# A change to a kernel

A Trainium2 kernel in raw Bass. Each change is traced through the code before it is run; then its result is given, and at the end why.

## The inputs

The reference program's inputs, by name, type and shape:

~~~text
x: float32 [16, 56, 256]
ctx_1024: float32 [16, 1500, 128]
mask_BxS2_bf1: bool [16, 1500]
L0_xattn_Wq: float32 [256, 2048]
L0_xattn_Wk: float32 [128, 1024]
L0_xattn_Wv: float32 [128, 1024]
L0_xattn_Wo: float32 [2048, 256]
L0_ffn_factors: float32 [8, 256, 256]
L0_ffn_bias: float32 [256]
L1_xattn_Wq: float32 [256, 2048]
L1_xattn_Wk: float32 [128, 2048]
L1_xattn_Wv: float32 [128, 2048]
L1_xattn_Wo: float32 [2048, 256]
L1_xattn_gq: float32 [128]
L1_xattn_gk: float32 [128]
L1_ffn_w_router: float32 [256, 16]
L1_ffn_we1: float32 [16, 256, 128]
L1_ffn_we3: float32 [16, 256, 128]
L1_ffn_we2: float32 [16, 128, 256]
L1_ffn_ws1: float32 [256, 512]
L1_ffn_ws3: float32 [256, 512]
L1_ffn_ws2: float32 [512, 256]
~~~

## The kernel

This version passes the check below. Parts that the changes do not touch are left out, as marked.

~~~python
# ... lines 1 to 3 stand in the diff
from concourse import mybir
F32 = mybir.dt.float32
F32R = mybir.dt.float32r
BF16 = mybir.dt.bfloat16
U8 = mybir.dt.uint8
ALU = mybir.AluOpType
ACT = mybir.ActivationFunctionType
AX = mybir.AxisListType
B, QS, D = 16, 56, 256
S, C = 1500, 128
H, HD, G0 = 16, 128, 8
KT, NT = 125, 12
QW, HALF = H * QS, H * QS // 2
TT, NTT = 112, 8
KC = D // 128
RANK, E, HS = 8, 16, 512
# ... lines 20 to 22 left out
RMS_EPS = 1e-5
MASKED = 32768.0
SCALE = float(HD) ** -0.5
# ... lines 26 to 53 stand in the diff
    dve.wait_ge(s.ln_stats, NTT)
    for j in range(NTT):
        dve.bn_aggr(m.meanvar[:, j, :], m.stats[:, j, :]).then_inc(s.ln_aggr, 1)
    dve.wait_ge(s.ln_aggr, NTT)
    dve.tensor_scalar(m.vareps[:, :], m.meanvar[:, :, 1], LN_EPS, None, ALU.add).then_inc(s.ln_var, 1)
# ... lines 59 to 61 left out
    for j in range(NTT):
        dve.tensor_scalar(m.xn[:, j, :], m.x[:, j, :], m.meanvar[:, j, 0:1], m.rstd[:, j:j + 1],
                          ALU.subtract, ALU.mult).then_inc(s.xn, 1)
# ... lines 65 to 72 left out
class Banks:
    def __init__(self, jobs, sems, count=8):
        self.jobs, self.sems, self.count = jobs, sems, count
    def number(self, n):
        return sum(j[0] == self.jobs[n][0] for j in self.jobs[:n + 1])
# ... lines 78 to 80 left out
def before_attention(nc, m, a, tag, sem):
    s = semaphores(sem, tag, LN_SEMAPHORES + ["ld_x", "ld_mask", "ld_const", "ld_w0", "ld_w1", "const", "ready", "on_act", "on_dve", "xnT",
                 "fold", "w_hi", "g_hi", "mcount"])
    jobs = [("act", "fold", i) for i in range(8)]
# ... lines 85 to 89 left out
    with ExitStack() as ctx:
        sb = lambda n, sh, dt: ctx.enter_context(nc.sbuf_tensor(f"{tag}_{n}", sh, dt))
# ... lines 92 to 102 left out
        def _(sp):
            sp.dma_start(wqT[:, :, :], a.wqT0).then_inc(s.ld_w0, 16)
            sp.dma_start(wkT0[:, :, :], a.wkT0).then_inc(s.ld_w0, 16)
            sp.dma_start(m.x[:, :, :], a.x).then_inc(s.ld_x, 16)
            sp.dma_start(wkT1[:, :, :], a.wkT1).then_inc(s.ld_w1, 16)
            sp.dma_start(wk1[:, :], a.wk1).then_inc(s.ld_w1, 16)
# ... lines 109 to 115 stand in the diff
            act.wait_ge(s.ld_w1, 32)
            act.activation(m.norm_hi[:, DVE_G * 512:], wk1[:, :], ACT.Copy).then_inc(s.w_hi, 1)
            for n, (who, kind, i) in enumerate(jobs):
                bank = bk[n % 8]
                if kind == "fold":
                    act.wait_ge(s.ready, n + 1)
                    act.activation(fold[:, 2 * i:2 * i + 2, :, :], bank[:, :], ACT.Copy, scale=SCALE).then_inc(s.on_act, 1)
                elif kind == "gram":
                    act.wait_ge(s.ready, n + 1)
                    act.activation(m.norm_hi[:, 512 * i:512 * i + 512], bank[:, :], ACT.Copy).then_inc(s.g_hi, 1)
                elif kind == "turn":
                    act.wait_ge(s.ready, n + 1)
                    act.activation(m.xnT[:, i // 2, HALF * (i % 2):HALF * (i % 2) + HALF], bank[:, 0:HALF],
                                   ACT.Copy).then_inc(s.on_act, 1)
# ... lines 130 to 135 left out
        def _(dve):
# ... lines 137 to 150 left out
            for n, (who, kind, i) in enumerate(jobs):
# ... lines 152 to 155 left out
                if kind == "gram":
                    dve.wait_ge(s.g_hi, i + 1)
                    cols = slice(512 * i, 512 * i + 512)
# ... lines 159 to 167 left out
        def _(pe):
            for n, (who, kind, i) in enumerate(jobs):
# ... lines 170 to 185 left out
                elif kind == "valid":
                    pe.wait_ge(s.mcount, 2)
                    pe.wait_ge(s.const, 1)
# ... lines 189 to 195 stand in the diff
                        last = pe.transpose(bank[:, TT * c:TT * c + TT], m.xn[:, j, 128 * (i // 2):128 * (i // 2) + 128],
                                            m.ident[0:TT, 0:TT])
                else:
                    if i == 0:
                        pe.wait_ge(s.on_act, 12)
                    h, half = i // 2, i % 2
                    for kc in range(KC):
                        last = pe.matmul(bank[:, 0:HALF], fold[:, h, kc, :], m.xnT[:, kc, HALF * half:HALF * half + HALF],
# ... lines 204 to 225 stand in the diff
        psum = lambda n, sh: ctx.enter_context(nc.psum_tensor(f"{tag}_{n}", sh, F32))
        land = sb("land", [C, S], F32)
# ... lines 228 to 235 stand in the diff
        acc = sb("acc", [KT, QW], F32)
# ... lines 237 to 243 stand in the diff
        psO = psum("psO", [128, 2, 512])
        block = ctx.enter_context(nc.Block())
        def bank_of(kind, t, half):
            return slots[:, ORDER.index((kind, t, half)) % 3, :]
        def wait_bank(pe, b, kind, t, half):
            at = ORDER.index((kind, t, half)) - 3
# ... lines 250 to 312 stand in the diff
                else:
# ... lines 314 to 360 stand in the diff
                    pool.tensor_tensor(acc[:, :], P[0][:, :], P[1][:, :], ALU.add).then_inc(s.acc, 1)
# ... lines 362 to 478 stand in the diff
                pe.wait_ge(s.acc, (NT - 1) * (b + 1))
                wait_bank(pe, b + 1, "D", 0, 0)
                out = bank_of("D", 0, 0)
                for j in range(QBLK):
# ... lines 483 to 485 left out
            def spread(b):
                pe.wait_ge(s.inv, b + 1)
                for half in range(2):
# ... lines 489 to 514 stand in the diff
                else:
# ... lines 516 to 552 stand in the diff
    s = semaphores(sem, tag, [
        "ld_land", "ld_nat0", "ld_nat1", "ctx_hi", "ctx_lo", "q_hi", "q_lo", "scores", "scaled", "probs", "pv", "acc",
        "den", "inv", "spread", "o_raw", "o_done"])
    LAG, NP = 2, 3
    with ExitStack() as ctx:
        sb = lambda n, sh, dt: ctx.enter_context(nc.sbuf_tensor(f"{tag}_{n}", sh, dt))
        psum = lambda n, sh: ctx.enter_context(nc.psum_tensor(f"{tag}_{n}", sh, F32))
        land = sb("land", [C, S], F32)
        chi = [sb(f"chi{i}", [C, S], F32R) for i in range(2)]
        clo = [sb(f"clo{i}", [C, S], F32R) for i in range(2)]
        nat = [sb(f"nat{i}", [KT, NT, C], F32) for i in range(2)]
        qhi = [sb(f"qhi{i}", [C, QW], F32R) for i in range(2)]
        qlo = [sb(f"qlo{i}", [C, QW], F32R) for i in range(2)]
        scaled = [sb(f"scaled{i}", [KT, QW], F32) for i in range(2)]
        P = [sb(f"probs{i}", [KT, QW], F32) for i in range(NP)]
        acc = sb("acc", [KT, QW], F32)
        norm_banks = psum("norm", [128, 2, 512])
        slots = psum("slots", [128, 2, 2, 512])
        psO = psum("psO", [128, 2, 512])
        block = ctx.enter_context(nc.Block())
        @block.sync
        def _(sp):
            def load_land(b):
                need(sp, s.ctx_lo, b)
                sp.dma_start(land[:, :], a.ctxT[:, bass.ds(b, 1), :]).then_inc(s.ld_land, 16)
            def load_nat(b, par):
                need(sp, s.pv, NT * (b - 1))
                sp.dma_start(nat[par][:, :, :], a.ctxN[bass.ds(b, 1), :, :, :]).then_inc((s.ld_nat0, s.ld_nat1)[par], 16)
            def body(b, par, nxt, nxt2):
                if nxt:
                    load_nat(b + 1, 1 - par)
                if nxt2:
                    load_land(b + 2)
# ... lines 586 to 590 left out
        def _(act):
            def high_parts(b, par):
                act.wait_ge(s.ld_land, 16 * (b + 1))
                need(act, s.scores, NT * (b - 1))
                act.activation(chi[par][:, :], land[:, :], ACT.Copy).then_inc(s.ctx_hi, 1)
                act.activation(qhi[par][:, :], m.qs[:, bass.ds(b, 1), :, :].rearrange("p o h q -> p (o h q)"),
                               ACT.Copy).then_inc(s.q_hi, 1)
            def exp(b, par, t):
                need(act, s.pv, NT * b + t + 1 - NP)
                if t >= NP:
                    need(act, s.acc, (NT - 1) * b + max(1, t - NP))
                else:
                    need(act, s.acc, (NT - 1) * b + t + 1 - NP)
                act.wait_ge(s.scaled, NT * b + t + 1)
                act.activation(P[t % NP][:, :], scaled[t % 2][:, :], ACT.Exp).then_inc(s.probs, 1)
            def values_out(b):
                act.wait_ge(s.pv, NT * b + NT)
                dst = m.qs[:, bass.ds(b, 1), :, :].rearrange("p o (a h) q -> p (o a) (h q)", a=2)
                act.activation(dst, psO[:, :, 0:HALF], ACT.Copy).then_inc(s.o_raw, 1)
            def body(b, par, nxt, nxt2):
# ... lines 611 to 618 stand in the diff
            high_parts(1, 1)
            for t in range(LAG):
                exp(0, 0, t)
            batches(act, body)
        @block.gpsimd
        def _(pool):
            def low_parts(b, par):
                pool.wait_ge(s.ctx_hi, b + 1)
                pool.tensor_tensor(clo[par][:, :], land[:, :], chi[par][:, :].bitcast(F32), ALU.subtract).then_inc(s.ctx_lo, 1)
            def add(b, par, t):
                pool.wait_ge(s.probs, NT * b + t + 1)
                if t == 1:
                    need(pool, s.den, b)
                    pool.tensor_tensor(acc[:, :], P[0][:, :], P[1][:, :], ALU.add).then_inc(s.acc, 1)
                else:
                    pool.wait_ge(s.acc, (NT - 1) * b + t - 1)
                    pool.tensor_tensor(acc[:, :], acc[:, :], P[t % NP][:, :], ALU.add).then_inc(s.acc, 1)
            def body(b, par, nxt, nxt2):
                for t in range(NT):
                    if t > 0:
                        add(b, par, t)
                    if t == 0 and nxt:
                        low_parts(b + 1, 1 - par)
# ... lines 642 to 644 left out
        def _(dve):
            def scale_scores(b, par, t):
                dve.wait_ge(s.scores, NT * b + t + 1)
                need(dve, s.probs, NT * b + t - 1)
                src = slots[0:KT, t % 2, :, 0:HALF].rearrange("p a (h q) -> p a h q", q=QS)
                rk = m.rk[:, bass.ds(b, 1), t, :].rearrange("p o (a h) -> p (o a) h", a=2).unsqueeze(3)
                dve.tensor_tensor(scaled[t % 2][:, :].rearrange("p (a h q) -> p a h q", a=2, q=QS), src,
                                  rk.to_broadcast([KT, 2, H // 2, QS]), ALU.mult).then_inc(s.scaled, 1)
            def query_low(b, par):
                dve.wait_ge(s.q_hi, b + 1)
                dve.tensor_tensor(qlo[par][:, :], m.qs[:, bass.ds(b, 1), :, :].rearrange("p o h q -> p (o h q)"),
                                  qhi[par][:, :].bitcast(F32), ALU.subtract).then_inc(s.q_lo, 1)
            def invert(b):
                dve.wait_ge(s.den, b + 1)
                dve.reciprocal(m.inv[0:QBLK, :], norm_banks[0:QBLK, 0, 0:TT]).then_inc(s.inv, 1)
            def normalise(b):
                dve.wait_ge(s.o_raw, b + 1)
                o = m.qs[:, bass.ds(b, 1), :, :].rearrange("p o (a h) q -> p (o a) (h q)", a=2)
                dve.wait_ge(s.spread, 2 * b + 2)
                dve.tensor_tensor(o, norm_banks[:, :, 0:HALF], o, ALU.mult).then_inc(s.o_done, 1)
# ... lines 665 to 672 stand in the diff
                        normalise(b - 1)
                    if nxt and t == 6:
                        query_low(b + 1, 1 - par)
# ... lines 676 to 682 left out
        def _(pe):
            def scores_half(b, par, t, half):
                if half == 0:
                    if t == 0:
                        pe.wait_ge(s.ctx_lo, b + 1)
                        pe.wait_ge(s.q_lo, b + 1)
                    need(pe, s.scaled, NT * b + t - 1)
                keys = slice(KT * t, KT * t + KT)
                cols = slice(HALF * half, HALF * half + HALF)
# ... lines 692 to 697 left out
            def values_half(b, par, t, half):
                if half == 0:
                    pe.wait_ge(s.probs, NT * b + t + 1)
                    if t == 0:
                        pe.wait_ge((s.ld_nat0, s.ld_nat1)[par], 8 * (b - par) + 16)
                        need(pe, s.o_raw, b)
                cols = slice(HALF * half, HALF * half + HALF)
                last = pe.matmul(psO[:, half, 0:HALF], nat[par][:, t, :], P[t % NP][:, cols], start=t == 0, stop=t == NT - 1)
                if half == 1:
                    last.then_inc(s.pv, 1)
            def sums(b):
                pe.wait_ge(s.acc, (NT - 1) * (b + 1))
                need(pe, s.o_done, b)
                for j in range(QBLK):
                    last = pe.matmul(norm_banks[:, 0, 0:TT], m.row_of[0:KT, 127 - j:255 - j], acc[:, TT * j:TT * j + TT],
                                     start=j == 0, stop=j == QBLK - 1)
                last.then_inc(s.den, 1)
            def spread(b):
# ... lines 716 to 722 stand in the diff
                start = isinstance(b, int) and b == 0
                for t in range(NT):
# ... lines 725 to 732 stand in the diff
                        values_half(b, par, t, half)
            for t in range(LAG):
# ... lines 735 to 739 left out
def between_layers(nc, m, a, tag, sem):
# ... lines 741 to 744 left out
    jobs = [("act", "vo", i) for i in range(8)]
# ... lines 746 to 751 left out
    with ExitStack() as ctx:
        sb = lambda n, sh, dt: ctx.enter_context(nc.sbuf_tensor(f"{tag}_{n}", sh, dt))
# ... lines 754 to 760 left out
        bias = sb("bias", [TT, D], F32)
# ... lines 762 to 782 left out
        def _(act):
# ... lines 784 to 801 left out
            for n in range(NQ + 3):
# ... lines 803 to 806 left out
                if 1 <= n <= NQ:
                    act.wait_ge(s.ms, n)
                    need(act, s.rinv, n - 2)
                    act.activation(std[(n - 1) % 2][:, :], bk[4 + (n - 1) % 2][:, 0:HALF], ACT.Sqrt, bias=m.eps[:, 0:1],
                                   scale=1.0 / HD).then_inc(s.std, 1)
# ... lines 812 to 919 left out
    jobs = [("act", "vo", i) for i in range(8)]
# ... lines 921 to 926 left out
        sb = lambda n, sh, dt: ctx.enter_context(nc.sbuf_tensor(f"{tag}_{n}", sh, dt))
# ... lines 928 to 967 left out
            def body(e, par, more):
                need(sp, s.w_lo, e - 1)
                sp.dma_start(we[par][:, :], a.experts[bass.ds(e, 1), :, :]).then_inc((s.ld_e0, s.ld_e1)[par], 16)
# ... lines 971 to 1000 left out
            def body(e, par, more):
                if more:
                    weights_high(e + 1, 1 - par)
                for half in range(2):
                    act.wait_ge(s.h1, 2 * e + half + 1)
                    need(act, s.hid, 2 * e + half - 1)
                    act.activation(silu[half][:, :], bk[half][:, 0:HALF], ACT.Silu).then_inc(s.silu, 1)
                    cols = slice(HALF * half, HALF * half + HALF)
                    need(act, s.y, 4 * (e - 1))
                    act.wait_ge(s.hid, 2 * e + half + 1)
                    act.activation(hhi[par][:, cols], hid[par][:, cols], ACT.Copy).then_inc(s.h_hi, 1)
# ... lines 1012 to 1016 left out
            def body(e, par, more):
                need(pool, s.y, 4 * (e - 1))
                pool.wait_ge(s.w_hi, e + 1)
                pool.tensor_tensor(wlo[par][:, :], we[par][:, :], whi[par][:, :].bitcast(F32), ALU.subtract).then_inc(s.w_lo, 1)
# ... lines 1021 to 1153 left out
def build(nc, a, out):
    with ExitStack() as ctx:
        sb = lambda n, sh, dt: ctx.enter_context(nc.sbuf_tensor(n, sh, dt))
        sem = lambda n: ctx.enter_context(nc.semaphore(n))
        m = Buffers()
        m.qs = sb("qs", [128, B, H, QS], F32)
        m.rk = sb("rk", [KT, B, NT, H], F32)
# ... lines 1161 to 1167 stand in the diff
            with ExitStack() as inner:
                add = lambda n, sh: inner.enter_context(nc.sbuf_tensor(f"{args[0]}_{n}", sh, F32))
                if run is before_attention:
# ... lines 1171 to 1188 left out
def kernel(**inputs):
# ... lines 1190 to 1202 left out
    side = lambda w: w.reshape(-1, 2, 128, 128).transpose(0, 2, 1, 3).reshape(-1, 128, 256)
    arrays = {
        "x": c(i["x"].reshape(8, 112, 256).transpose(1, 0, 2)),
        "ctxT": c(ctx.transpose(2, 0, 1)),
        "ctxN": c(ctx.reshape(16, 12, 125, 128).transpose(0, 2, 1, 3)),
# ... lines 1208 to 1214 stand in the diff
        "factors": c(i["L0_ffn_factors"].reshape(8, 2, 128, 256).transpose(2, 1, 0, 3)),
        "bias": i["L0_ffn_bias"].reshape(1, 256),
        "wq1": chunks(i["L1_xattn_Wq"]), "wkT1": heads(i["L1_xattn_Wk"], 16), "wvT1": heads(i["L1_xattn_Wv"], 16),
# ... lines 1218 to 1231 left out
~~~

## The check

Each version is built for the chip and then run in the instruction-level simulator with its race detector on. The run must end, and the outputs must be finite and agree with the reference within bounds. A version can fail by a data race, a semaphore race, a deadlock, NaN or inf, wrong values, a read of memory that it has not written, or a refusal by the build. The simulator fills memory that was never written with NaN and refuses most reads of bytes that still belong to an earlier tile.

## Change 1, to the kernel above

~~~diff
--- before.py
+++ after.py
@@ -1,3 +1,5 @@
+import collections
+import itertools
 from collections import namedtuple
 from contextlib import ExitStack
 import concourse.bass as bass
@@ -26,28 +28,37 @@
 QBLK = 8
 NG = 4
 DVE_G = 3
-STEPS = ["MMMMMM", "MMMMMMM", "MMMMMMA", "MMMMMA", "NATNTN"] + ["NNNANN"] * 5 + ["NANNAN"] * 2
-SIDE = "".join(STEPS)
-NSIDE = len(SIDE)
-STEP_AT = [sum(len(x) for x in STEPS[:t]) for t in range(NT + 1)]
-PLACES = {kind: [k for k in range(NSIDE) if SIDE[k] == kind] for kind in "MTNA"}
-SIDE_V = sum(x != "A" for x in SIDE)
-SIDE_A = SIDE.count("A")
+NPROD, LAG_N, NLOW = 4, 2, 4
+NBLK = NT * DVE_G
+Job = namedtuple("Job", "kind b i")
+STEPS = ["MNMANM", "MNMANMN"] + ["NMNAMNM"] * 4 + ["NNMANMN"] * 3 + ["NTANTNN", "NANNA", ""]
+JOBS, STEP_JOBS = [], {}
+def plan():
+    made = collections.Counter()
+    def add(kind, b):
+        JOBS.append(Job(kind, b, made[kind, b]))
+        made[kind, b] += 1
+        return len(JOBS) - 1
+    STEP_JOBS[-1, 0] = [add(kind, 0) for kind in "M" * (2 * NT) + "TT"]
+    for b in range(B):
+        for t in range(NT):
+            STEP_JOBS[b, t] = [add(kind, b + 1 if kind in "MT" else b) for kind in STEPS[t] if kind in "NA" or b + 1 < B]
+    assert all(made[kind, b] == n for b in range(B) for kind, n in zip("MTNA", (2 * NT, 2, NBLK, NT)))
+plan()
+COUNTS = {kinds: list(itertools.accumulate(job.kind in kinds for job in JOBS)) for kinds in ("A", "N", "MTN")}
+def number(n, kinds):
+    return COUNTS[kinds][n]
+def job_at(kind, b, i):
+    return JOBS.index(Job(kind, b, i))
+def last_of(b, kinds):
+    return max(n for t in range(NT) for n in STEP_JOBS.get((b, t), []) if JOBS[n].kind in kinds) if b >= 0 else 2 * NT - 1
 ORDER = [("S", 0, 0), ("S", 0, 1), ("S", 1, 0), ("S", 1, 1), ("D", 0, 0), ("E", 0, 0), ("E", 0, 1)]
 ORDER += [("S", t, half) for t in range(2, NT) for half in range(2)]
 assert len(ORDER) % 3 == 0
-NBLK = NT * DVE_G
-assert (SIDE.count("M"), SIDE.count("T"), SIDE.count("N"), SIDE_A) == (2 * NT, 2, NBLK, NT)
 def need(eng, sem, value):
     if isinstance(value, int) and value <= 0:
         return
     eng.wait_ge(sem, value)
-def side_number(k):
-    return SIDE[:k].count(SIDE[k])
-def side_done(s, batch, k):
-    if SIDE[k] == "A":
-        return s.side_act, SIDE_A * batch + SIDE[:k + 1].count("A")
-    return s.side_dve, SIDE_V * batch + sum(x != "A" for x in SIDE[:k + 1])
 def layer_norm_vector(dve, m, s):
     for j in range(NTT):
         dve.bn_stats(m.stats[:, j, :], m.x[:, j, :]).then_inc(s.ln_stats, 1)
@@ -109,7 +120,6 @@
             sp.dma_start(masku[:, :, :], a.mask_cols).then_inc(s.ld_mask, 16)
             sp.dma_start(m.ident[:, :], a.ident).then_inc(s.ld_const, 16)
             sp.dma_start(m.row_of[:, :], a.row_of).then_inc(s.ld_const, 16)
-            sp.dma_start(m.pick[:, :, :], a.pick).then_inc(s.ld_const, 16)
         @block.scalar
         def _(act):
             layer_norm_scalar(act, m, s)
@@ -189,7 +199,7 @@
                     last = pe.matmul(bank[:, 0:B], m.ones[0:KT, :], msum[:, :], start=True, stop=True)
                 elif kind == "turn":
                     if i == 0:
-                        pe.wait_ge(s.ld_const, 48)
+                        pe.wait_ge(s.ld_const, 32)
                         pe.wait_ge(s.xn, NTT)
                     for c in range(4):
                         j = 4 * (i % 2) + c
@@ -204,22 +214,17 @@
                                          start=kc == 0, stop=kc == KC - 1)
                 last.then_inc(s.ready, 1)
 def batches(eng, body):
-    body(0, 0, True, True)
-    body(1, 1, True, True)
-    with eng.Fori(1, B // 2 - 1) as i:
-        body(2 * i, 0, True, True)
-        body(2 * i + 1, 1, True, True)
-    body(B - 2, 0, True, False)
-    body(B - 1, 1, False, False)
-def tile_ahead(lag, b, par, t, nxt):
+    for b in range(B):
+        body(b, b % 2, b + 1 < B, b + 2 < B)
+def tile_ahead(lag, b, t):
     if t + lag < NT:
-        return [(b, par, t + lag)]
-    return [(b + 1, 1 - par, t + lag - NT)] if nxt else []
+        return [(b, t + lag)]
+    return [(b + 1, t + lag - NT)] if b + 1 < B else []
 def first_attention(nc, m, a, tag, sem):
     s = semaphores(sem, tag, [
         "ld_land", "ld_nat0", "ld_nat1", "ctx_hi", "ctx_lo", "q_hi", "q_lo", "nat_hi", "xq", "shift",
         "scores", "probs", "pv", "acc", "den", "inv", "spread", "o_raw", "o_done",
-        "side_pe", "side_dve", "side_act", "ksum", "rk_pre", "act_passed", "dve_passed"])
+        "side_pe", "side_dve", "side_act", "half_sum", "ksum", "rk_pre"])
     NP = 3
     with ExitStack() as ctx:
         sb = lambda n, sh, dt: ctx.enter_context(nc.sbuf_tensor(f"{tag}_{n}", sh, dt))
@@ -228,8 +233,7 @@
         chi = [sb(f"chi{i}", [C, S], F32R) for i in range(2)]
         clo = [sb(f"clo{i}", [C, S], F32R) for i in range(2)]
         nat = [sb(f"nat{i}", [KT, NT, C], F32) for i in range(2)]
-        nhi = sb("nhi", [KT, NT, C], F32R)
-        xq = sb("xq", [KT, NT, C], F32)
+        xq = sb("xq", [KT, NT, C], F32R)
         qhi = [sb(f"qhi{i}", [C, QW], F32R) for i in range(2)]
         qlo = [sb(f"qlo{i}", [C, QW], F32R) for i in range(2)]
         P = [sb(f"probs{i}", [KT, QW], F32) for i in range(NP)]
@@ -237,7 +241,7 @@
         top = sb("top", [KT, QW], F32)
         negmax = sb("negmax", [TT, QBLK], F32)
         shift = [sb(f"shift{i}", [TT, QW], F32R) for i in range(2)]
-        prod = [sb(f"prod{i}", [KT, 4, C], F32) for i in range(2)]
+        prod = [sb(f"prod{i}", [KT, 4, C], F32) for i in range(NPROD)]
         msq = sb("msq", [KT, NT, H], F32)
         side = [psum(f"side{i}", [128, 512]) for i in range(3)]
         slots = psum("slots", [128, 3, 512])
@@ -250,63 +254,66 @@
             while True:
                 if at < 0:
                     b, at = b - 1, at + len(ORDER)
-                if isinstance(b, int) and b < 0:
+                if b < 0:
                     return
                 kind, t, half = ORDER[at]
-                if kind == "S" and isinstance(b, int) and b == B:
-                    at -= 3
-                    continue
-                if kind == "S":
-                    return need(pe, s.probs, 2 * (NT * b + t) + half + 1)
-                if not (isinstance(b, int) and b == 0):
-                    return pe.wait_ge(*((s.inv, b) if kind == "D" else (s.o_done, 2 * b - 1 + half)))
+                if kind == "S" and b < B:
+                    return pe.wait_ge(s.probs, 2 * (NT * b + t) + half + 1)
+                if kind == "D" and b > 0:
+                    return pe.wait_ge(s.inv, b)
+                if kind == "E" and b > 0:
+                    return pe.wait_ge(s.o_done, 2 * b - 1 + half)
                 at -= 3
+        def side_done(eng, n):
+            if JOBS[n].kind == "A":
+                eng.wait_ge(s.side_act, number(n, "A"))
+            else:
+                eng.wait_ge(s.side_dve, number(n, "MTN"))
         @block.sync
         def _(sp):
             def load_land(b):
-                need(sp, s.ctx_lo, b)
-                sp.dma_start(land[:, :], a.ctxT[:, bass.ds(b, 1), :]).then_inc(s.ld_land, 16)
-            def load_nat(b, par):
+                need(sp, s.ctx_lo, NLOW * b)
+                sp.dma_start(land[:, :], a.ctxT[:, b, :]).then_inc(s.ld_land, 16)
+            def load_nat(b):
                 need(sp, s.pv, NT * (b - 1))
-                sp.dma_start(nat[par][:, :, :], a.ctxN[bass.ds(b, 1), :, :, :]).then_inc((s.ld_nat0, s.ld_nat1)[par], 16)
-            def body(b, par, nxt, nxt2):
-                if nxt:
-                    load_nat(b + 1, 1 - par)
-                if nxt2:
-                    load_land(b + 2)
+                need(sp, s.xq, b - 1)
+                sp.dma_start(nat[b % 2][:, :, :], a.ctxN[b, :, :, :]).then_inc((s.ld_nat0, s.ld_nat1)[b % 2], 16)
             load_land(0)
-            load_nat(0, 0)
+            load_nat(0)
             load_land(1)
-            batches(sp, body)
+            for b in range(1, B):
+                load_nat(b)
+                if b + 1 < B:
+                    load_land(b + 1)
         @block.scalar
         def _(act):
-            def high_parts(b, par):
+            def high_parts(b):
                 act.wait_ge(s.ld_land, 16 * (b + 1))
-                need(act, s.scores, 2 * NT * (b - 1))
-                act.activation(chi[par][:, :], land[:, :], ACT.Copy).then_inc(s.ctx_hi, 1)
-                act.activation(qhi[par][:, :], m.qs[:, bass.ds(b, 1), :, :].rearrange("p o h q -> p (o h q)"),
-                               ACT.Copy).then_inc(s.q_hi, 1)
-            def nat_high(b, par):
-                act.wait_ge((s.ld_nat0, s.ld_nat1)[par], 8 * (b - par) + 16)
-                need(act, s.xq, b)
-                act.activation(nhi[:, :, :], nat[par][:, :, :], ACT.Copy).then_inc(s.nat_hi, 1)
-            def norms(b, par, k):
-                t = side_number(k)
-                act.wait_ge(s.side_pe, NSIDE * b + k + 1)
+                if b >= 2:
+                    act.wait_ge(s.scores, 2 * NT * (b - 1))
+                    act.wait_ge(s.side_pe, last_of(b - 2, "NA") + 1)
+                act.activation(chi[b % 2][:, :], land[:, :], ACT.Copy).then_inc(s.ctx_hi, 1)
+                act.activation(qhi[b % 2][:, :], m.qs[:, b, :, :].rearrange("p h q -> p (h q)"), ACT.Copy).then_inc(s.q_hi, 1)
+            def nat_high(b):
+                act.wait_ge((s.ld_nat0, s.ld_nat1)[b % 2], 16 * (b // 2) + 16)
+                if b > 0:
+                    act.wait_ge(s.side_dve, number(last_of(b - 1, "N"), "MTN"))
+                act.activation(xq[:, :, :], nat[b % 2][:, :, :], ACT.Copy).then_inc(s.nat_hi, 1)
+            def norms(n):
+                b, t = JOBS[n].b, JOBS[n].i
+                act.wait_ge(s.side_pe, n + 1)
                 if t == 0:
                     need(act, s.rk_pre, b)
-                bank = side[k % 3]
+                bank = side[n % 3]
                 for c in range(4):
                     sq = bank[0:KT, 128 * c:128 * c + 128]
                     last = act.activation(sq, sq, ACT.Square, accum_out=msq[:, t, 12 + c:13 + c])
                 last.then_inc(s.side_act, 1)
             def norms_out(b):
                 act.wait_ge(s.ksum, NBLK * (b + 1))
-                act.wait_ge(s.side_act, SIDE_A * (b + 1))
-                act.sem_inc(s.act_passed, 1)
-                act.activation(m.rk[:, bass.ds(b, 1), :, :].rearrange("p o t h -> p (o t) h"), msq[:, :, :], ACT.Copy,
-                               bias=RMS_EPS, scale=1.0 / HD).then_inc(s.rk_pre, 1)
-            def exp(b, par, t):
+                act.wait_ge(s.side_act, NT * (b + 1))
+                act.activation(m.rk[:, b, :, :], msq[:, :, :], ACT.Copy, bias=RMS_EPS, scale=1.0 / HD).then_inc(s.rk_pre, 1)
+            def exp(b, t):
                 need(act, s.pv, NT * b + t + 1 - NP)
                 if t >= NP:
                     need(act, s.acc, (NT - 1) * b + max(1, t - NP))
@@ -314,47 +321,43 @@
                     need(act, s.acc, (NT - 1) * b + t + 1 - NP)
                 for i in range(2):
                     act.wait_ge(s.scores, 2 * (NT * b + t) + i + 1)
-                    act.sem_inc(s.act_passed, 1)
-                    bias = m.mask_bias[:, bass.ds(b, 1), t].rearrange("p o -> p o")
                     act.activation(P[t % NP][:, HALF * i:HALF * i + HALF], bank_of("S", t, i)[0:KT, 0:HALF], ACT.Exp,
-                                   bias=bias).then_inc(s.probs, 1)
+                                   bias=m.mask_bias[:, b, t:t + 1]).then_inc(s.probs, 1)
             def values_out(b):
                 act.wait_ge(s.pv, NT * b + NT)
-                dst = m.qs[:, bass.ds(b, 1), :, :].rearrange("p o (a h) q -> p (o a) (h q)", a=2)
-                act.activation(dst, psO[:, :, 0:HALF], ACT.Copy, scale=m.valid[:, bass.ds(b, 1)]).then_inc(s.o_raw, 1)
-            def body(b, par, nxt, nxt2):
+                dst = m.qs[:, b, :, :].rearrange("p (a h) q -> p a (h q)", a=2)
+                act.activation(dst, psO[:, :, 0:HALF], ACT.Copy, scale=m.valid[:, b:b + 1]).then_inc(s.o_raw, 1)
+            high_parts(0)
+            nat_high(0)
+            high_parts(1)
+            exp(0, 0)
+            for b in range(B):
                 for t in range(NT):
-                    if t == NT - 1 and nxt2:
-                        high_parts(b + 2, par)
-                    for tile in tile_ahead(1, b, par, t, nxt):
+                    if t == NT - 1 and b + 2 < B:
+                        high_parts(b + 2)
+                    for tile in tile_ahead(1, b, t):
                         exp(*tile)
-                    if t == 0:
-                        norms_out(b)
-                    if nxt and t == 1:
-                        nat_high(b + 1, 1 - par)
-                    if nxt:
-                        for k in range(STEP_AT[t], STEP_AT[t + 1]):
-                            if SIDE[k] == "A":
-                                norms(b + 1, 1 - par, k)
+                    for n in STEP_JOBS[b, t]:
+                        if JOBS[n].kind == "A":
+                            norms(n)
                 values_out(b)
-            high_parts(0, 0)
-            nat_high(0, 0)
-            act.wait_ge(s.ctx_lo, 1)
-            high_parts(1, 1)
-            for k in range(NSIDE):
-                if SIDE[k] == "A":
-                    norms(0, 0, k)
-            exp(0, 0, 0)
-            batches(act, body)
+                norms_out(b)
+                if b + 1 < B:
+                    nat_high(b + 1)
         @block.gpsimd
         def _(pool):
-            def low_parts(b, par):
+            def context_low(b, i):
                 pool.wait_ge(s.ctx_hi, b + 1)
-                pool.tensor_tensor(clo[par][:, :], land[:, :], chi[par][:, :].bitcast(F32), ALU.subtract).then_inc(s.ctx_lo, 1)
+                cols = slice(S // NLOW * i, S // NLOW * (i + 1))
+                pool.tensor_tensor(clo[b % 2][:, cols], land[:, cols], chi[b % 2][:, cols].bitcast(F32),
+                                   ALU.subtract).then_inc(s.ctx_lo, 1)
+            def query_low(b):
                 pool.wait_ge(s.q_hi, b + 1)
-                pool.tensor_tensor(qlo[par][:, :], m.qs[:, bass.ds(b, 1), :, :].rearrange("p o h q -> p (o h q)"),
-                                   qhi[par][:, :].bitcast(F32), ALU.subtract).then_inc(s.q_lo, 1)
-            def add(b, par, t):
+                if b >= 2:
+                    pool.wait_ge(s.scores, 2 * NT * (b - 1))
+                pool.tensor_tensor(qlo[b % 2][:, :], m.qs[:, b, :, :].rearrange("p h q -> p (h q)"),
+                                   qhi[b % 2][:, :].bitcast(F32), ALU.subtract).then_inc(s.q_lo, 1)
+            def add(b, t):
                 pool.wait_ge(s.probs, 2 * (NT * b + t + 1))
                 if t == 1:
                     need(pool, s.den, b)
@@ -362,117 +365,134 @@
                 else:
                     pool.wait_ge(s.acc, (NT - 1) * b + t - 1)
                     pool.tensor_tensor(acc[:, :], acc[:, :], P[t % NP][:, :], ALU.add).then_inc(s.acc, 1)
-            def body(b, par, nxt, nxt2):
+            def halve(n):
+                buf = prod[(number(n, "N") - 1) % NPROD]
+                pool.wait_ge(s.side_dve, number(n, "MTN"))
+                pool.tensor_tensor(buf[:, :, 0:C // 2], buf[:, :, 0:C // 2], buf[:, :, C // 2:C], ALU.add).then_inc(s.half_sum, 1)
+            for i in range(NLOW):
+                context_low(0, i)
+            query_low(0)
+            for b in range(B):
                 for t in range(NT):
                     if t > 0:
-                        add(b, par, t)
-                    if t == 0 and nxt:
-                        low_parts(b + 1, 1 - par)
-            low_parts(0, 0)
-            batches(pool, body)
+                        add(b, t)
+                    if b + 1 < B:
+                        if t < NLOW:
+                            context_low(b + 1, t)
+                        elif t == NLOW:
+                            query_low(b + 1)
+                    for n in STEP_JOBS[b, t]:
+                        if JOBS[n].kind == "N":
+                            halve(n)
         @block.vector
         def _(dve):
-            def keep_max(b, par, k):
-                i = side_number(k)
-                t, half = i // 2, i % 2
+            def keep_max(n):
+                b, t, half = JOBS[n].b, JOBS[n].i // 2, JOBS[n].i % 2
                 cols = slice(HALF * half, HALF * half + HALF)
-                bank = side[k % 3][0:KT, 0:HALF]
-                bias = m.mask_bias[:, bass.ds(b, 1), t].rearrange("p o -> p o")
-                if t > 0:
-                    dve.wait_ge(*side_done(s, b, PLACES["M"][i - 2]))
-                dve.wait_ge(s.side_pe, NSIDE * b + k + 1)
+                bank = side[n % 3][0:KT, 0:HALF]
+                bias = m.mask_bias[:, b, t:t + 1]
+                dve.wait_ge(s.side_pe, n + 1)
                 if t == 0:
                     dve.tensor_scalar(top[:, cols], bank, bias, None, ALU.add).then_inc(s.side_dve, 1)
                 else:
+                    dve.wait_ge(s.side_dve, number(job_at("M", b, JOBS[n].i - 2), "MTN"))
                     dve.scalar_tensor_tensor(top[:, cols], bank, bias, top[:, cols], ALU.add, ALU.max).then_inc(s.side_dve, 1)
-            def turn_max(b, par, k):
-                i = side_number(k)
-                dve.wait_ge(s.side_pe, NSIDE * b + k + 1)
+            def turn_max(n):
+                b, i = JOBS[n].b, JOBS[n].i
+                dve.wait_ge(s.side_pe, n + 1)
                 need(dve, s.shift, b)
-                bank = side[k % 3][0:TT, 0:4 * KT].rearrange("p (j k) -> p j k", k=KT)
+                bank = side[n % 3][0:TT, 0:4 * KT].rearrange("p (j k) -> p j k", k=KT)
                 dve.tensor_reduce(negmax[:, 4 * i:4 * i + 4], bank, AX.X, ALU.max, negate=True).then_inc(s.side_dve, 1)
                 if i == 1:
-                    dve.wait_ge(*side_done(s, b, k))
+                    dve.wait_ge(s.side_dve, number(n, "MTN"))
                     need(dve, s.scores, 2 * NT * (b - 1))
-                    dve.tensor_tensor(shift[par][:, :].rearrange("p (j c) -> p j c", c=TT),
+                    dve.tensor_tensor(shift[b % 2][:, :].rearrange("p (j c) -> p j c", c=TT),
                                       negmax[:, :].unsqueeze(2).to_broadcast([TT, QBLK, TT]),
                                       m.ident[0:TT, 0:TT].unsqueeze(1).to_broadcast([TT, QBLK, TT]),
                                       ALU.mult).then_inc(s.shift, 1)
-            def add_products(b, i):
-                t, g = i // DVE_G, i % DVE_G
-                dve.wait_ge(*side_done(s, b, PLACES["N"][i]))
-                dve.tensor_reduce(msq[:, t, 4 * g:4 * g + 4], prod[i % 2][:, :, :], AX.X, ALU.add).then_inc(s.ksum, 1)
-            def norms(b, par, k):
-                i = side_number(k)
+            def twice_less_high(b):
+                dve.wait_ge(s.nat_hi, b + 1)
+                dve.scalar_tensor_tensor(xq[:, :, :].bitcast(F32), nat[b % 2][:, :, :], 2.0, xq[:, :, :].bitcast(F32),
+                                         ALU.mult, ALU.subtract).then_inc(s.xq, 1)
+            def multiply(n):
+                b, i, g = JOBS[n].b, JOBS[n].i, number(n, "N") - 1
                 if i == 0:
-                    dve.wait_ge(s.nat_hi, b + 1)
-                    dve.scalar_tensor_tensor(xq[:, :, :], nat[par][:, :, :], 2.0, nhi[:, :, :].bitcast(F32),
-                                             ALU.mult, ALU.subtract).then_inc(s.xq, 1)
                     dve.wait_ge(s.xq, b + 1)
+                need(dve, s.ksum, g + 1 - NPROD)
+                dve.wait_ge(s.side_pe, n + 1)
+                bank = side[n % 3][0:KT, :].rearrange("p (h c) -> p h c", c=C)
+                xt = xq[:, i // DVE_G, :].bitcast(F32)
+                dve.tensor_tensor(prod[g % NPROD][:, :, :], bank, xt.unsqueeze(1).to_broadcast([KT, 4, C]),
+                                  ALU.mult).then_inc(s.side_dve, 1)
+            def add_up(b, i):
+                t, g, at = i // DVE_G, i % DVE_G, NBLK * b + i
+                if i == 0:
                     need(dve, s.rk_pre, b)
-                need(dve, s.ksum, NBLK * b + i - 1)
-                dve.wait_ge(s.side_pe, NSIDE * b + k + 1)
-                bank = side[k % 3][0:KT, :].rearrange("p (h c) -> p h c", c=C)
-                dve.tensor_tensor(prod[i % 2][:, :, :], bank, xq[:, i // DVE_G, :].unsqueeze(1).to_broadcast([KT, 4, C]),
-                                  ALU.mult).then_inc(s.side_dve, 1)
-                if i > 0:
-                    add_products(b, i - 1)
-                if i == NBLK - 1:
-                    add_products(b, i)
-            def side_job(b, par, k):
-                {"M": keep_max, "N": norms, "T": turn_max}[SIDE[k]](b, par, k)
+                dve.wait_ge(s.half_sum, at + 1)
+                dve.tensor_reduce(msq[:, t, 4 * g:4 * g + 4], prod[at % NPROD][:, :, 0:C // 2], AX.X, ALU.add).then_inc(s.ksum, 1)
+            def side_job(n):
+                if JOBS[n].kind == "M":
+                    keep_max(n)
+                elif JOBS[n].kind == "T":
+                    turn_max(n)
+                elif JOBS[n].kind == "N":
+                    multiply(n)
+                    if JOBS[n].i >= LAG_N:
+                        add_up(JOBS[n].b, JOBS[n].i - LAG_N)
             def invert(b):
                 dve.wait_ge(s.den, b + 1)
                 dve.reciprocal(m.inv[0:QBLK, :], bank_of("D", 0, 0)[0:QBLK, 0:TT]).then_inc(s.inv, 1)
             def normalise(b):
                 dve.wait_ge(s.o_raw, b + 1)
-                o = m.qs[:, bass.ds(b, 1), :, :].rearrange("p o (a h) q -> p (o a) (h q)", a=2)
+                o = m.qs[:, b, :, :].rearrange("p (a h) q -> p a (h q)", a=2)
                 for half in range(2):
                     dve.wait_ge(s.spread, 2 * b + half + 1)
                     dve.tensor_tensor(o[:, half, :], bank_of("E", 0, half)[:, 0:HALF], o[:, half, :],
                                       ALU.mult).then_inc(s.o_done, 1)
-            def body(b, par, nxt, nxt2):
-                start = isinstance(b, int) and b == 0
+            for n in STEP_JOBS[-1, 0]:
+                side_job(n)
+            twice_less_high(0)
+            for b in range(B):
                 for t in range(NT):
-                    if t == 0 and nxt:
-                        side_job(b + 1, 1 - par, 0)
-                    if t == 0 and not start:
+                    jobs = STEP_JOBS[b, t]
+                    if t == 0 and b > 0:
+                        for n in jobs[:1]:
+                            side_job(n)
                         invert(b - 1)
-                    if t == 1 and not start:
+                        twice_less_high(b)
+                        jobs = jobs[1:]
+                    if t == 1 and b > 0:
                         normalise(b - 1)
-                    if nxt:
-                        for k in range(max(1, STEP_AT[t]), STEP_AT[t + 1]):
-                            if SIDE[k] != "A":
-                                side_job(b + 1, 1 - par, k)
-            for k in range(NSIDE):
-                if SIDE[k] != "A":
-                    side_job(0, 0, k)
-            batches(dve, body)
+                    for n in jobs:
+                        side_job(n)
+                    if t == NT - 1:
+                        for i in range(NBLK - LAG_N, NBLK):
+                            add_up(b, i)
             invert(B - 1)
             normalise(B - 1)
         @block.tensor
         def _(pe):
-            def scores_half(b, par, t, half):
+            def scores_half(b, t, half):
                 if half == 0 and t == 0:
-                    pe.wait_ge(s.ctx_lo, b + 1)
+                    pe.wait_ge(s.ctx_lo, NLOW * (b + 1))
                     pe.wait_ge(s.q_lo, b + 1)
                     pe.wait_ge(s.shift, b + 1)
                 wait_bank(pe, b, "S", t, half)
                 keys = slice(KT * t, KT * t + KT)
                 cols = slice(HALF * half, HALF * half + HALF)
                 out = bank_of("S", t, half)[0:KT, 0:HALF]
-                pe.matmul(out, clo[par][:, keys], qhi[par][:, cols], start=True, stop=False)
-                pe.matmul(out, chi[par][:, keys], qlo[par][:, cols], start=False, stop=False)
-                pe.matmul(out, chi[par][:, keys], qhi[par][:, cols], start=False, stop=False)
-                pe.matmul(out, m.ones_r[:, :], shift[par][:, cols], start=False, stop=True).then_inc(s.scores, 1)
-            def values_half(b, par, t, half):
+                pe.matmul(out, clo[b % 2][:, keys], qhi[b % 2][:, cols], start=True, stop=False)
+                pe.matmul(out, chi[b % 2][:, keys], qlo[b % 2][:, cols], start=False, stop=False)
+                pe.matmul(out, chi[b % 2][:, keys], qhi[b % 2][:, cols], start=False, stop=False)
+                pe.matmul(out, m.ones_r[:, :], shift[b % 2][:, cols], start=False, stop=True).then_inc(s.scores, 1)
+            def values_half(b, t, half):
                 if half == 0:
                     pe.wait_ge(s.probs, 2 * (NT * b + t + 1))
                     if t == 0:
-                        pe.wait_ge((s.ld_nat0, s.ld_nat1)[par], 8 * (b - par) + 16)
+                        pe.wait_ge((s.ld_nat0, s.ld_nat1)[b % 2], 16 * (b // 2) + 16)
                         need(pe, s.o_raw, b)
                 cols = slice(HALF * half, HALF * half + HALF)
-                last = pe.matmul(psO[:, half, 0:HALF], nat[par][:, t, :], P[t % NP][:, cols], start=t == 0, stop=t == NT - 1)
+                last = pe.matmul(psO[:, half, 0:HALF], nat[b % 2][:, t, :], P[t % NP][:, cols], start=t == 0, stop=t == NT - 1)
                 if half == 1:
                     last.then_inc(s.pv, 1)
             def sums(b):
@@ -489,26 +509,24 @@
                     wait_bank(pe, b + 1, "E", 0, half)
                     out = bank_of("E", 0, half)
                     for j in range(4):
-                        last = pe.matmul(out[:, TT * j:TT * j + TT], m.pick[:, 4 * half + j, :], m.inv[:, :],
+                        last = pe.matmul(out[:, TT * j:TT * j + TT], m.ident[:, 4 * half + j:4 * half + j + 1].to_broadcast([128, 128]), m.inv[:, :],
                                          start=True, stop=True)
                     last.then_inc(s.spread, 1)
-            def side_job(b, par, k):
-                kind, i = SIDE[k], side_number(k)
-                bank = side[k % 3]
-                if k == 0:
-                    pe.wait_ge(s.ctx_hi, b + 1)
-                    pe.wait_ge(s.q_hi, b + 1)
-                if k >= 3:
-                    pe.wait_ge(*side_done(s, b, k - 3))
-                elif not (isinstance(b, int) and b == 0):
-                    pe.wait_ge(*side_done(s, b - 1, max(j for j in range(NSIDE) if j % 3 == k)))
+            def side_job(n):
+                kind, b, i = JOBS[n]
+                bank = side[n % 3]
+                if n >= 3:
+                    side_done(pe, n - 3)
                 if kind == "M":
                     t, half = i // 2, i % 2
-                    last = pe.matmul(bank[0:KT, 0:HALF], chi[par][:, KT * t:KT * t + KT],
-                                     qhi[par][:, HALF * half:HALF * half + HALF], start=True, stop=True)
+                    if i == 0:
+                        pe.wait_ge(s.ctx_hi, b + 1)
+                        pe.wait_ge(s.q_hi, b + 1)
+                    last = pe.matmul(bank[0:KT, 0:HALF], chi[b % 2][:, KT * t:KT * t + KT],
+                                     qhi[b % 2][:, HALF * half:HALF * half + HALF], start=True, stop=True)
                 elif kind == "T":
                     if i == 0:
-                        pe.wait_ge(*side_done(s, b, PLACES["M"][-1]))
+                        side_done(pe, last_of(b - 1, "M"))
                     for c in range(4):
                         j = 4 * i + c
                         last = pe.transpose(bank[0:TT, KT * c:KT * c + KT], top[:, TT * j:TT * j + TT], m.ident[0:KT, 0:KT])
@@ -516,37 +534,33 @@
                     t, g = (i // DVE_G, i % DVE_G) if kind == "N" else (i, DVE_G)
                     keys, cols = slice(KT * t, KT * t + KT), slice(512 * g, 512 * g + 512)
                     if kind == "A":
-                        if t == 0:
-                            pe.wait_ge(s.ctx_lo, b + 1)
-                        pe.matmul(bank[0:KT, :], clo[par][:, keys], m.norm_hi[:, cols], start=True, stop=False)
-                    pe.matmul(bank[0:KT, :], chi[par][:, keys], m.norm_lo[:, cols], start=kind == "N", stop=False)
-                    last = pe.matmul(bank[0:KT, :], chi[par][:, keys], m.norm_hi[:, cols], start=False, stop=True)
+                        pe.matmul(bank[0:KT, :], clo[b % 2][:, keys], m.norm_hi[:, cols], start=True, stop=False)
+                    pe.matmul(bank[0:KT, :], chi[b % 2][:, keys], m.norm_lo[:, cols], start=kind == "N", stop=False)
+                    last = pe.matmul(bank[0:KT, :], chi[b % 2][:, keys], m.norm_hi[:, cols], start=False, stop=True)
                 last.then_inc(s.side_pe, 1)
-            def body(b, par, nxt, nxt2):
-                start = isinstance(b, int) and b == 0
+            for n in STEP_JOBS[-1, 0]:
+                side_job(n)
+            for half in range(2):
+                scores_half(0, 0, half)
+            for b in range(B):
                 for t in range(NT):
-                    jobs = list(range(STEP_AT[t], STEP_AT[t + 1])) if nxt else []
+                    jobs = list(STEP_JOBS[b, t])
                     def side_jobs(count):
-                        for k in jobs[:count]:
-                            side_job(b + 1, 1 - par, k)
+                        for n in jobs[:count]:
+                            side_job(n)
                         del jobs[:count]
-                    if t == 1 and not start:
+                    if t == 1 and b > 0:
                         spread(b - 1)
                     for half in range(2):
-                        for tile in tile_ahead(1, b, par, t, nxt):
+                        for tile in tile_ahead(1, b, t):
                             scores_half(*tile, half)
-                        if half == 1 and t == 0 and not start:
+                        if half == 1 and t == 0 and b > 0:
                             sums(b - 1)
                         side_jobs(len(jobs) // (4 - half))
-                    values_half(b, par, t, 0)
+                    values_half(b, t, 0)
                     side_jobs(len(jobs) // 2)
-                    values_half(b, par, t, 1)
+                    values_half(b, t, 1)
                     side_jobs(len(jobs))
-            for k in range(NSIDE):
-                side_job(0, 0, k)
-            for half in range(2):
-                scores_half(0, 0, 0, half)
-            batches(pe, body)
             sums(B - 1)
             spread(B - 1)
 def second_attention(nc, m, a, tag, sem):
@@ -611,8 +625,8 @@
                 for t in range(NT):
                     if t == NT - LAG and nxt2:
                         high_parts(b + 2, par)
-                    for tile in tile_ahead(LAG, b, par, t, nxt):
-                        exp(*tile)
+                    for bt, tt in tile_ahead(LAG, b, t):
+                        exp(bt, bt % 2, tt)
                 values_out(b)
             high_parts(0, 0)
             act.wait_ge(s.ctx_lo, 1)
@@ -665,8 +679,8 @@
             def body(b, par, nxt, nxt2):
                 start = isinstance(b, int) and b == 0
                 for t in range(NT):
-                    for tile in tile_ahead(LAG, b, par, t, nxt):
-                        scale_scores(*tile)
+                    for bt, tt in tile_ahead(LAG, b, t):
+                        scale_scores(bt, bt % 2, tt)
                     if t == 0 and not start:
                         invert(b - 1)
                     if t == 1 and not start:
@@ -716,7 +730,7 @@
                 pe.wait_ge(s.inv, b + 1)
                 for half in range(2):
                     for j in range(4):
-                        last = pe.matmul(norm_banks[:, half, TT * j:TT * j + TT], m.pick[:, 4 * half + j, :], m.inv[:, :],
+                        last = pe.matmul(norm_banks[:, half, TT * j:TT * j + TT], m.ident[:, 4 * half + j:4 * half + j + 1].to_broadcast([128, 128]), m.inv[:, :],
                                          start=True, stop=True)
                     last.then_inc(s.spread, 1)
             def body(b, par, nxt, nxt2):
@@ -725,8 +739,8 @@
                     if t == 1 and not start:
                         spread(b - 1)
                     for half in range(2):
-                        for tile in tile_ahead(LAG, b, par, t, nxt):
-                            scores_half(*tile, half)
+                        for bt, tt in tile_ahead(LAG, b, t):
+                            scores_half(bt, bt % 2, tt, half)
                         if half == 1 and t == 0 and not start:
                             sums(b - 1)
                     for half in range(2):
@@ -1161,7 +1175,6 @@
         m.ident = sb("ident", [128, 128], F32)
         m.ones = sb("ones", [128, 128], F32)
         m.row_of = sb("row_of", [128, 255], F32)
-        m.pick = sb("pick", [128, QBLK, 128], F32)
         m.inv = sb("inv", [128, TT], F32)
         m.eps = sb("eps", [128, 1], F32)
         def with_norm_buffers(run, *args):
@@ -1208,7 +1221,6 @@
         "mask_cols": c(mask.reshape(16, 12, 125).transpose(2, 0, 1)),
         "ident": np.eye(128, dtype=np.float32),
         "row_of": np.repeat(np.eye(1, 255, 127, dtype=np.float32), 128, axis=0),
-        "pick": np.repeat(np.eye(128, 8, dtype=np.float32)[:, :, None], 128, axis=2),
         "tri": np.tril(np.ones((16, 16), np.float32), -1).reshape(1, 16, 16),
         "wqT0": heads(i["L0_xattn_Wq"], 16), "wkT0": heads(i["L0_xattn_Wk"], 8), "wvT0": heads(i["L0_xattn_Wv"], 8),
         "wo0": c(i["L0_xattn_Wo"].reshape(16, 128, 256).transpose(1, 0, 2)),
~~~

### Trace

1. Hunks in order.
 - Imports: `collections` and `itertools`.
 - Plan: the string `SIDE` is replaced by the globals `JOBS`, `STEP_JOBS`, `COUNTS`. Norm jobs "N"/"A" of batch b now run during batch b; "M"/"T" run one batch ahead.
 - `before_attention`: the `m.pick` load is dropped, and PE waits on `ld_const` for 32.
 - `batches`: fully unrolled. `tile_ahead` returns pairs.
 - `first_attention`: `half_sum` added; `nhi` dropped; `xq` is F32R; `prod` has 4 buffers.
 - `wait_bank` and `side_done` are rewritten.
 - SP: `load_nat` and `load_land` waits.
 - ACT: `high_parts`, `nat_high`, `norms`, `norms_out`, main loop.
 - Pool: `context_low` in four parts, `query_low`, `halve`.
 - DVE: `multiply`, `add_up`, `twice_less_high`, main loop.
 - PE: job waits, broadcast of `m.ident`.
 - `second_attention`: callers unpack pairs; `m.ident` broadcast.
 - `build` and `kernel`: `pick` removed.

2. Plan. For b from 0 to 14 every letter of `STEPS[t]` is kept. For b = 15 the filter `if kind in "NA" or b + 1 < B` drops M and T. The M letters are 3 + 3 + 4·3 + 3·2 = 24, which agrees with `2 * NT`. The assertion fixes the rest at 2 T, 36 N and 12 A per batch. It runs at import, so a wrong string would stop there; the schedule is traced on the counts that it demands. `STEPS[0]` is `"MNMANM"`.

3. `COUNTS["MTN"]` is inclusive, and each M, T and N job gives one `side_dve` increment. Prologue jobs are n = 0..25, and PE at n = 3 waits for `side_dve` 1, which is job 0 on bank 0. At n = 26 (M of batch 1), `side_done(pe, 23)` waits for 24. When job n-3 is an A, the wait is on `side_act`, also an inclusive count. Bank reuse is ordered by these waits.

4. SP and `land`. `load_land(1)` waits for `ctx_lo` 4, given by `context_low(0, 0..3)`. `load_land(2)` waits for 8, given by Pool in steps (0,0) to (0,3). Each `context_low` follows `ctx_hi`, so ACT has read `land` by then. `load_nat(2)` waits for `pv` 12 and `xq` 1, so values and `twice_less_high(0)` have finished with `nat[0]`; the ACT read precedes the latter through `nat_hi`. No overlap is found.

5. Can `chi`, `clo` or `qhi` be overwritten too soon? `high_parts(2)` waits for `scores` 24 and for `side_pe` at the last N/A job of batch 0. That job is in step (0,10), and PE issues it before step 11. The `clo` write follows `ctx_hi`, so it inherits that order. `query_low(2)` waits for `scores` 24. These places hold.

6. `prod` ring. `multiply` with g = 4 waits for `ksum` 1, so the sum over buffer 0 has ended. That sum waited for `half_sum` 1, and Pool's in-place `halve` waited for `side_dve`. Pool touches SBUF only. With `LAG_N` = 2 the sum that `multiply` needs was already issued, so the ring of four does not block itself.

7. `xq`. ACT writes it as F32R, and DVE then rewrites it with the same pattern through a bitcast after `nat_hi`. `nat_high(b + 1)` waits for the last `multiply` of batch b. The next question is whether every `multiply` with i = 0 finds `xq` already incremented. Incrementers: `twice_less_high(0)` before the loop, and `twice_less_high(b)` inside `if t == 0 and b > 0:`.

8. DVE loop, first trip: b = 0, t = 0. Jobs are M N M (A) N M. The first N waits for `s.xq` 1, which the prologue call supplies.

9. DVE loop, middle trip: b = 7, t = 0. `for n in jobs[:1]: side_job(n)` runs M of batch 8, then `invert(6)`, then `twice_less_high(7)` raises `xq` to 8. The first N of batch 7 is in `jobs[1:]` and waits for 8. This works because the leading letter is an M.

10. DVE loop, last trip: b = 15, t = 0. Batch 16 does not exist, so the list is N, A, N. Now `jobs[:1]` is the N job with b = 15, i = 0. `side_job` calls `multiply`, and `if i == 0: dve.wait_ge(s.xq, b + 1)` asks for 16. So far `twice_less_high` has run for 0 to 14, which gives 15. The sixteenth increment comes from `twice_less_high(15)`, which stands after this wait in the same Vector stream. No other engine increments `s.xq`. The wait can never be met.

11. Consequence. `invert(14)` is also behind that wait, so `s.inv` stays at 14. PE stops in `spread(14)` at `pe.wait_ge(s.inv, b + 1)`, asking for 15. `norms_out(15)` never sees `ksum` 576. The jam does not depend on timing.

12. Is there an earlier stop in batches 1 to 14? At (1,0) DVE runs one M; PE issues it after the first scores half, since 6 // 4 = 1. PE then issues `sums(0)`, whose bank wait is `probs` of batch 1, tile 0, half 1; ACT issued that in step (0,11). `invert(0)` therefore proceeds. `twice_less_high(1)` needs `nat_high(1)`, which follows `norms_out(0)`; that needs `ksum` 36, supplied by the closing `add_up` calls at t = 11. These trips advance.

13. `m.ident[:, 4 * half + j:...]` broadcast gives element (p, m) equal to 1 only for p = 4·half + j, which is what `pick` held. A step of 0 lies in the free dimension, and dim 0 still gives the partitions, as the Trainium skill's page "SBUF — State Buffer" requires. The `ld_const` total is now 2·16 = 32. Other waiters on it, if any, stand in left-out lines.

14. `second_attention`: with `bt % 2` as parity, `batches` passes integers everywhere, and `LAG` = 2 pairs unpack correctly. The old `8 * (b - par) + 16` still gives the right count.

15. Weighing. No race was found in the traced buffers before batch 15. The certain fault is the last trip of the Vector loop, where filtering removes the leading M and puts `multiply` for batch 15 ahead of the instruction that feeds it. The forecast is a deadlock there; the remaining doubt is the plan's assertion or a hidden line stopping it sooner.

Verdict before the run: it deadlocks (chance of passing: 3 in 100).

### Result

The version deadlocked.

~~~text
DeadlockException: Deadlock detected!
simulate(): machine quiescent with 17 timeline(s) still parked — deadlock:
  Core 0: DVE waits for an instruction of its own.
  The program has branches, so an instruction said to be still to come may never run.
  Core 0: DVE is stuck at I-8780 (EventSemaphore, just before kernel.py:425): l0_xq (Sem128) is 15 and must be >= 16. DVE I-8785 (TensorScalarPtr, kernel.py:415) would add 1, but comes 3 instructions after this wait, on the same engine.
  Core 0: ACT is stuck at I-2691 (Activation, kernel.py:324): l0_scores (Sem130) is 364 and must be >= 365. PE I-15059 (Matmult, kernel.py:487) would add 1, but comes 12 i
~~~

## Trying a fix

Step 10 found this: `l0_xq` is 15, the wait in `multiply` asks for 16, and I-8785 is `twice_less_high(15)`. ACT's `l0_scores` 365 belongs to `exp(15, 2)`, whose PE matmul stands behind `spread(14)`. Only a leading M may precede `twice_less_high`. The message is cut.

~~~diff
--- before.py
+++ after.py
@@ -457,9 +457,10 @@
                     jobs = STEP_JOBS[b, t]
                     if t == 0 and b > 0:
-                        for n in jobs[:1]:
+                        lead = 1 if JOBS[jobs[0]].kind == "M" else 0
+                        for n in jobs[:lead]:
                             side_job(n)
                         invert(b - 1)
                         twice_less_high(b)
-                        jobs = jobs[1:]
+                        jobs = jobs[lead:]
                     if t == 1 and b > 0:
                         normalise(b - 1)
~~~

Batches 1 to 14 keep their order. In batch 15 `invert(14)` needs `sums(14)`, which PE issues before any job of that batch, and `twice_less_high(15)` needs `nat_high(15)`, fed by sums that DVE closed in step (14,11). Both N jobs then follow, so no count changes and no cycle appears. The risk is a fault the jam hid: the last sums and spread, the unrolled `second_attention`, or a left-out line. A pass is likely. Chance of passing: 85 in 100.

The patched version passed the check.

The run confirms the order of `invert(14)`, `twice_less_high(15)` and the N jobs, and shows no second fault in this program; the patched version was not run on a chip. The patch cures the fault: batches 1 to 14 still run their leading M early, and batch 15 has no M to run. It adds no wait and gives up no part of the change. The printed code shows no other place to mend.

## Why change 1 failed

An engine runs its stream in order, so an increment that stands behind a wait on the same engine cannot satisfy that wait. The rule comes from the code and the message. Before the change, `norms` issued the `xq` write directly ahead of its own wait, so no choice of first job could separate them. The Trainium skill's page "Debugging Trainium Hangs" lists unsatisfiable semaphore waits as a cause of hangs, so a chip would hang too (not run).

The trace in hindsight. The forecast was right, and step 10 decided it. The recounts agree: 24 M, 2 T, 36 N and 12 A per batch, `ksum` 36·16 = 576, and `s.inv` 14 after `invert(13)`. The first result settles the doubt in step 15 about the plan's assertion, since the program was built and ran, and it bears out step 12, since batches 1 to 14 advanced. Step 11's stop of PE in `spread(14)` fits ACT's 364 of 365 but is not named in the printed message. Step 13 left other `ld_const` waiters to left-out lines; the patched version passed, so none of them stops the run.

To carry over. When a schedule is filtered for the last batch and code takes its first job by position, write out that batch's list and check that the job taken does not wait for an increment issued later on the same engine.
